# Graph neural network with on-chip edge sorting, message passing and attention

A Trainium2 kernel in raw Bass, and a series of changes to it. Each change is traced through the code, then its result is given.

The kernel sorts the edges by radix passes of 256 digits, gathers and sums messages per edge tile, and then runs node passes that multiply, normalise and activate node rows. `sort_pass` works in `ITERS` trips over `SLOTS` = 4 slots: the vector engine builds one-hot digits, the tensor engine counts them in PSUM, and gpsimd scatters the records to DRAM. `node_pass` handles batches of 768 rows in two alternating buffer sets, with sync loading, the tensor engine transposing and multiplying, the scalar and vector engines finishing rows, and gpsimd storing. Inside a block, order across engines comes from semaphores wrapped in `Counter`, whose `at` adds a base that `close` moves on. Dependent steps on one engine are ordered by explicit waits as well, for instance through `link`.

## The inputs

The reference program's inputs, by name, type and shape:

~~~text
x: float32 [50000, 256]
src: int32 [25000]
dst: int32 [25000]
edge_type_16: int32 [25000]
edge_weight: float32 [25000]
L0_gnn_W_l: float32 [256, 256]
L0_gnn_b_l: float32 [256]
L0_gnn_W_r: float32 [256, 256]
L1_gnn_W1: float32 [16, 64, 4, 4]
L1_gnn_root1: float32 [256, 256]
L1_gnn_bias1: float32 [256]
L1_gnn_W2: float32 [16, 64, 4, 4]
L1_gnn_root2: float32 [256, 256]
L1_gnn_bias2: float32 [256]
L2_gnn_W: float32 [256, 256]
L2_gnn_b: float32 [256]
L3_gnn_W1: float32 [256, 256]
L3_gnn_b1: float32 [256]
L3_gnn_W2: float32 [256, 256]
L3_gnn_att_src: float32 [256]
L3_gnn_att_dst: float32 [256]
L3_gnn_b2: float32 [256]
~~~

## The kernel

This version passes the check below. Parts that the changes do not touch are left out, as marked.

~~~python
from contextlib import ExitStack
import concourse.bass as bass
from concourse import mybir
F32 = mybir.dt.float32
BF16 = mybir.dt.bfloat16
I32 = mybir.dt.int32
ALU = mybir.AluOpType
ACT = mybir.ActivationFunctionType
AX = mybir.AxisListType
P = 128
SLOTS = 4
R = 6
PAIRS = R // 2
EPS = 1e-5
FAR = 1000000.0
RELS = 16
class Counter:
    def __init__(self, sem):
        self.sem = sem
        self.base = 0
    def at(self, n):
        return n + self.base
    def close(self, steps):
        self.base += steps
def gnn_kernel(nc, A, out):
    x_in = A["x"]
    N, D = x_in.shape
    E = A["src"].shape[0]
    T = -(-E // P)
    EP = P * T
    FULLP = E // T
    RESTE = E - FULLP * T
    assert D == 256 and T % SLOTS == 0 and N < 256 * 256
    ITERS = T // SLOTS
    AUX = 4
    DW = D + AUX
    HEAD = N + 1
    AGGR = -(-(HEAD + P) // P) * P
    BATCH = P * R
    NBATCH = N // BATCH
    PEEL = NBATCH % 2
    LOOPS = NBATCH // 2
    REST = N - NBATCH * BATCH
    assert 0 < REST <= P
    NT = NBATCH * R + 1
    C2 = D // P
    ctx = ExitStack()
    with ctx:
        def sb(name, shape, dt=F32, stack=ctx):
            return stack.enter_context(nc.sbuf_tensor(name, shape, dt))
        def counter(name):
            return Counter(ctx.enter_context(nc.semaphore(name)))
        def dram(name, shape, dt=F32):
            return nc.dram_tensor(name, shape, dt, kind="Internal").ap()
# ... lines 55 to 98 left out
        ed.inhead = sb("inhead", [P, T])
        ed.intail = sb("intail", [P, T])
        ed.back = sb("back", [P, P])
        ed.dst = sb("dst_idx", [P, T], I32)
        ed.rel = sb("rel", [P, T])
        w_rel = sb("w_rel", [P, T])
        rel_hot = sb("rel_hot", [96, T * P], BF16)
        aux = sb("aux", [P, T, AUX])
        load = [counter(f"load{i}") for i in range(4)]
        stored = [counter(f"stored{i}") for i in range(3)]
        idx_ready = [counter(f"idx_ready{k}") for k in range(SLOTS)]
        gathered = [counter(f"gathered{k}") for k in range(SLOTS)]
        gathered2 = [counter(f"gathered_b{k}") for k in range(SLOTS)]
        scattered = [counter(f"scattered{k}") for k in range(SLOTS)]
        msg_ready = [counter(f"msg_ready{k}") for k in range(SLOTS)]
        acc_ready = [counter(f"acc_ready{k}") for k in range(SLOTS)]
        row_ready = [counter(f"row_ready{k}") for k in range(SLOTS)]
        relw_ready = [counter(f"relw_ready{k}") for k in range(SLOTS)]
        prod_ready = [counter(f"prod_ready{k}") for k in range(SLOTS)]
        turned = [counter(f"turned{k}") for k in range(SLOTS)]
        turned_sb = [counter(f"turned_sb{k}") for k in range(SLOTS)]
        product = [counter(f"product{k}") for k in range(SLOTS)]
        pre_ready = [counter(f"pre_ready{k}") for k in range(SLOTS)]
        batch_done = [counter(f"batch_done{k}") for k in range(2)]
        batch_out = [counter(f"batch_out{k}") for k in range(2)]
# ... lines 124 to 131 left out
        def link(eng, ins):
            chain.close(1)
            ins.then_inc(chain.sem, 1)
            eng.wait_ge(chain.sem, chain.base)
        with ExitStack() as tmp:
# ... lines 137 to 147 left out
            tp = tmp.enter_context(nc.psum_tensor("tp", [P, 4, 512], F32))
            bc = tmp.enter_context(nc.psum_tensor("bc", [P, 2, 512], F32))
# ... lines 150 to 155 left out
            def _(sp):
                loads = 0
                for i, n in enumerate(("L0_gnn_W_l", "L0_gnn_W_r")):
                    sp.dma_start(w_raw[:, i], A[n].rearrange("(c p) n -> p c n", p=P)).then_inc(load[0].sem, 16)
                    loads += 1
                for n, src in plain.items():
                    sp.dma_start(mats[n][:, :, :], A[src].rearrange("(c p) n -> p c n", p=P)).then_inc(load[0].sem, 16)
                    loads += 1
                for i, n in enumerate(("L3_gnn_att_src", "L3_gnn_att_dst")):
                    for c in range(C2):
                        sp.dma_start(att_col[:, i, c:c + 1], A[n][c * P:(c + 1) * P].rearrange("(p a) -> p a", a=1)).then_inc(load[0].sem, 16)
                        loads += 1
                sp.dma_start(b_l2[:, :], A["L2_gnn_b"].rearrange("(a d) -> a d", a=1).broadcast_to([P, D])).then_inc(load[0].sem, 16)
                sp.dma_start(b_g1[:, :], A["L3_gnn_b1"].rearrange("(a d) -> a d", a=1).broadcast_to([P, D])).then_inc(load[0].sem, 16)
                loads += 2
                for i in range(4):
                    for k in range(3):
                        sp.dma_start(b_raw[k:k + 1, i, :], b_dram[i].rearrange("(a d) -> a d", a=1)).then_inc(load[0].sem, 16)
                        loads += 1
                sp.wait_ge(pool_step.sem, 1)
                for i, n in enumerate(("L1_gnn_W1", "L1_gnn_W2")):
                    for k in range(3):
                        for j in range(4):
                            sp.dma_start(rel_raw[32 * k:32 * k + RELS, i, j * D:(j + 1) * D].rearrange("r (b o) -> r b o", o=4),
                                         A[n].rearrange("r b i o -> i r b o")[j]).then_inc(load[1].sem, 16)
                load[0].close(16 * loads)
                load[1].close(16 * 24)
            @block.gpsimd
            def _(pool):
                pool.memset(rel_raw[:, :, :], 0.0).then_inc(pool_step.sem, 1)
                pool.memset(ones[:, :], 1.0)
                pool.memset(onesb[:, :], 1.0)
                pool.memset(eps_col[:, 0:1], EPS / 4)
                pool.memset(eps_col[:, 1:2], EPS)
                pool.memset(zero_b[:, :], 0.0)
                pool.iota(iota[:, :], [[1, D]], base=0, channel_multiplier=0, allow_small_or_imprecise_dtypes=True)
                pool.iota(rel_iota[:, :], [[0, 3], [1, 32]], base=0, channel_multiplier=0, allow_small_or_imprecise_dtypes=True)
                pool.iota(part[:, :], [[0, 1]], base=0, channel_multiplier=1, allow_small_or_imprecise_dtypes=True).then_inc(pool_step.sem, 1)
                pool.wait_ge(pool_step.sem, 2)
                pool.affine_select(ident[:, :], ones[:, :], [[-1, P]], ALU.is_equal, 0.0, base=0, channel_multiplier=1)
                pool.affine_select(identb[:, :], onesb[:, :], [[-1, P]], ALU.is_equal, 0.0, base=0, channel_multiplier=1)
                pool.affine_select(lower[:, :], ones[:, :], [[1, P]], ALU.is_gt, 0.0, base=0, channel_multiplier=-1)
                pool.affine_select(lowerb[:, :], onesb[:, :], [[1, P]], ALU.is_gt, 0.0, base=0, channel_multiplier=-1)
                pool.affine_select(upper[:, :], ones[:, :], [[-1, P]], ALU.is_gt, 0.0, base=0, channel_multiplier=1).then_inc(pool_step.sem, 1)
            pool_step.close(3)
            @block.vector
            def _(dve):
# ... lines 203 to 214 left out
                ready.close(1)
                dve.nop().then_inc(ready.sem, 1)
                link(dve, dve.tensor_copy(b_part[:, 0], b_raw[:, :, :]))
                link(dve, dve.tensor_tensor(b_raw[:, :, :], b_raw[:, :, :], b_part[:, 0], ALU.subtract))
# ... lines 219 to 245 left out
            def _(pe):
                pe.wait_ge(ready.sem, ready.base)
                done = chain.base - 2 - 6
                srcs = (lambda j, c: w_raw[:, 0, j, c * P:(c + 1) * P],
                        lambda j, c: w_raw[:, 1, j, c * P:(c + 1) * P],
                        lambda j, c: mats["g2"][:, j, c * P:(c + 1) * P])
                for i, s in enumerate(srcs):
                    if i:
                        pe.wait_ge(chain.sem, done + 2 * i)
                    for j in range(C2):
                        for c in range(C2):
                            ins = pe.transpose(tp[:, c, j * P:(j + 1) * P], s(j, c), ident[:, :])
                    ins.then_inc(pe_step.sem, 1)
                pe.wait_ge(chain.sem, done + 6)
                for i in range(2):
                    for c in range(C2):
                        ins = pe.matmul(bc[:, i, 0:D], att_bc[:, i, c, :], w2t[:, c, :], start=(c == 0), stop=(c == C2 - 1))
                ins.then_inc(pe_step.sem, 1)
                pe_step.close(4)
        def sort_pass(name, read, digit, write):
            with ExitStack() as tmp:
                rec = sb(f"rec_{name}", [P, T, 4], F32, tmp)
                raw = sb(f"raw_{name}", [P, 3, T], I32, tmp)
                key = sb(f"key_{name}", [P, T], I32, tmp)
                dig_i = sb(f"digi_{name}", [P, T], I32, tmp)
                dig = sb(f"dig_{name}", [P, T], F32, tmp)
                hot = sb(f"hot_{name}", [P, SLOTS, D], BF16, tmp)
                hist = sb(f"hist_{name}", [P, D], BF16, tmp)
                total = sb(f"total_{name}", [P, D], F32, tmp)
                place = sb(f"place_{name}", [P, D], F32, tmp)
                junk = sb(f"junk_{name}", [P, D], F32, tmp)
                rank = sb(f"rank_{name}", [P, SLOTS], F32, tmp)
                to = sb(f"to_{name}", [P, SLOTS], I32, tmp)
                out_rec = sb(f"outrec_{name}", [P, SLOTS, 4], F32, tmp)
                ph = tmp.enter_context(nc.psum_tensor(f"ph_{name}", [P, 3, 512], F32))
                n_load = 1 if read is None else 2 * len(read)
                chain0 = {}
                block = tmp.enter_context(nc.Block())
                @block.sync
                def _(sp):
                    if read is None:
                        sp.dma_start(rec[:, :, :].rearrange("p t f -> p (t f)"),
                                     sorted_lo[1:EP + 1, :].rearrange("(p t) f -> p (t f)", p=P)).then_inc(load[0].sem, 16)
                    else:
                        sp.wait_ge(ready.sem, ready.at(1))
                        for i, src in enumerate(read):
                            sp.dma_start(raw[0:FULLP, i, :], src[0:FULLP * T].rearrange("(p t) -> p t", t=T)).then_inc(load[0].sem, 16)
                            sp.dma_start(raw[FULLP:FULLP + 1, i, 0:RESTE], src[FULLP * T:E].rearrange("(a t) -> a t", a=1)).then_inc(load[0].sem, 16)
                load[0].close(16 * n_load)
                n_read = 0 if read is None else len(read)
                @block.vector
                def _(dve):
                    if read is not None:
                        dve.memset(raw[:, 1:3, :], 0)
                        dve.memset(rec[:, :, 3:4], 0.0)
                        dve.memset(raw[:, 0, :], N).then_inc(ready.sem, 1)
                    dve.wait_ge(load[0].sem, load[0].base)
                    for i in range(3 if read is not None else 0):
                        link(dve, dve.tensor_copy(rec[:, :, i], raw[:, i, :]))
                    link(dve, dve.tensor_copy(key[:, :], rec[:, :, 0]))
                    op, by = (ALU.bitwise_and, 255) if digit == 0 else (ALU.logical_shift_right, 8)
                    link(dve, dve.tensor_scalar(dig_i[:, :], key[:, :], by, None, op))
                    link(dve, dve.tensor_copy(dig[:, :], dig_i[:, :]))
                    with dve.Fori(0, ITERS) as i:
                        for k in range(SLOTS):
                            dve.wait_ge(product[k].sem, product[k].at(i))
                            dve.tensor_scalar(hot[:, k, :], iota[:, :], dig[:, bass.ds(i * SLOTS + k, 1)], None, ALU.is_equal).then_inc(msg_ready[k].sem, 1)
                    dve.wait_ge(pe_step.sem, pe_step.at(1))
                    link(dve, dve.tensor_copy(hist[:, :], ph[:, 0, 0:D]))
                    chain0["hist"] = chain.base
                    dve.wait_ge(pe_step.sem, pe_step.at(2))
                    link(dve, dve.tensor_copy(total[:, :], ph[:, 2, 0:D]))
                    link(dve, dve.tensor_tensor_scan(place[:, :], ones[:, 0:1].broadcast_to([P, D]), total[:, :], 0.0, ALU.mult, ALU.add))
                    link(dve, dve.tensor_tensor(place[:, :], place[:, :], total[:, :], ALU.subtract))
                    link(dve, dve.tensor_tensor(place[:, :], place[:, :], ph[:, 1, 0:D], ALU.add))
                    with dve.Fori(0, ITERS) as i:
                        for k in range(SLOTS):
                            before_k = acc_ready[(k - 1) % SLOTS]
                            dve.tensor_scalar(hot[:, k, :], iota[:, :], dig[:, bass.ds(i * SLOTS + k, 1)], None, ALU.is_equal).then_inc(turned[k].sem, 1)
                            dve.wait_ge(turned[k].sem, turned[k].at(i + 1))
                            dve.wait_ge(before_k.sem, before_k.at(i + (k > 0)))
                            dve.scalar_tensor_tensor(junk[:, :], place[:, :], 1.0, hot[:, k, :], ALU.mult, ALU.mult, accum_out=rank[:, k:k + 1]).then_inc(turned_sb[k].sem, 1)
                            dve.wait_ge(turned_sb[k].sem, turned_sb[k].at(i + 1))
                            dve.tensor_tensor(place[:, :], place[:, :], hot[:, k, :], ALU.add).then_inc(acc_ready[k].sem, 1)
                            dve.wait_ge(scattered[k].sem, scattered[k].at(i * 16))
                            dve.tensor_copy(out_rec[:, k, :], rec[:, bass.ds(i * SLOTS + k, 1), :].rearrange("p a f -> p (a f)"))
                            dve.tensor_scalar(to[:, k:k + 1], rank[:, k:k + 1], 1.0, None, ALU.add).then_inc(row_ready[k].sem, 1)
                if read is not None:
                    ready.close(1)
                @block.tensor
                def _(pe):
                    pe.matmul(ph[:, 0, 0:D], identb[:, :], zero_b[:, :], start=True, stop=False)
                    with pe.Fori(0, ITERS) as i:
                        for k in range(SLOTS):
                            pe.wait_ge(msg_ready[k].sem, msg_ready[k].at(i + 1))
                            pe.matmul(ph[:, 0, 0:D], identb[:, :], hot[:, k, :], start=False, stop=False).then_inc(product[k].sem, 1)
                    pe.matmul(ph[:, 0, 0:D], identb[:, :], zero_b[:, :], start=False, stop=True).then_inc(pe_step.sem, 1)
                    pe.wait_ge(chain.sem, chain0["hist"])
                    pe.matmul(ph[:, 1, 0:D], lowerb[:, :], hist[:, :], start=True, stop=True)
                    pe.matmul(ph[:, 2, 0:D], onesb[:, :], hist[:, :], start=True, stop=True).then_inc(pe_step.sem, 1)
                @block.gpsimd
                def _(pool):
                    with pool.Fori(0, ITERS) as i:
                        for k in range(SLOTS):
                            pool.wait_ge(row_ready[k].sem, row_ready[k].at(i + 1))
                            pool.nop(nofuse=True)
                            pool.indirect_dma_start(
                                out=write[:, :], out_offset=bass.IndirectOffsetOnAxis(ap=to[:, k:k + 1], axis=0),
                                in_=out_rec[:, k, :], in_offset=None, bounds_check=EP, oob_is_err=False).then_inc(scattered[k].sem, 16)
                    for k in range(SLOTS):
                        pool.wait_ge(scattered[k].sem, scattered[k].at(16 * ITERS))
                for k in range(SLOTS):
                    product[k].close(ITERS); msg_ready[k].close(ITERS); acc_ready[k].close(ITERS)
                    turned[k].close(ITERS); turned_sb[k].close(ITERS); row_ready[k].close(ITERS)
                    scattered[k].close(16 * ITERS)
                pe_step.close(2)
        with ExitStack() as tmp:
            zeros = sb("zeros", [P, 28 * DW], F32, tmp)
            edge_key = sb("edge_key", [1, 4], F32, tmp)
            block = tmp.enter_context(nc.Block())
            Q = AGGR // P
            assert Q % 28 == 0
            @block.vector
            def _(dve):
                dve.memset(edge_key[:, :], -1.0)
                dve.memset(zeros[:, :], 0.0).then_inc(ready.sem, 1)
            @block.sync
            def _(sp):
                sp.wait_ge(ready.sem, ready.at(1))
                for a, w in ((agg_d, DW), (agg_s, D)):
                    v = a.rearrange("(p q r) d -> q p (r d)", p=P, r=28)
                    for q in range(Q // 28):
                        sp.dma_start(v[q], zeros[:, 0:28 * w]).then_inc(cleared.sem, 16)
                for a in (by_dst, by_src):
                    for r in (0, EP + 1):
                        sp.dma_start(a[r:r + 1, :], edge_key[:, :]).then_inc(cleared.sem, 16)
                sp.wait_ge(cleared.sem, cleared.at(16 * (2 * (Q // 28) + 4)))
            cleared.close(16 * (2 * (Q // 28) + 4))
            ready.close(1)
# ... lines 385 to 388 left out
        def prepare(o, src_dram, name, with_rel):
            C = RELS + 1 if with_rel else 1
            with ExitStack() as tmp:
# ... lines 392 to 404 left out
                V = sb("V_" + name, [P, C, T], F32, tmp)
# ... lines 406 to 408 left out
                ph = tmp.enter_context(nc.psum_tensor("ph_" + name, [P, 2, 512], F32))
                pc = tmp.enter_context(nc.psum_tensor("pc_" + name, [P, 2, 512], F32))
# ... lines 411 to 413 left out
                def _(sp):
                    for t_, r0 in ((prv, 0), (rec, 1), (nxt, 2)):
                        sp.dma_start(t_[:, :, :].rearrange("p t f -> p (t f)"),
                                     src_dram[r0:r0 + EP, :].rearrange("(p t) f -> p (t f)", p=P)).then_inc(load[0].sem, 16)
# ... lines 418 to 481 left out
                def _(pe):
                    pe.wait_ge(chain.sem, marks["diag"])
                    pe.matmul(ph[:, 0, 0:P], ones[:, :], diag[:, 0, :], start=True, stop=True)
                    pe.matmul(ph[:, 1, 0:P], ones[:, :], diag[:, 1, :], start=True, stop=True).then_inc(pe_step.sem, 1)
                    pe.wait_ge(chain.sem, marks["runs"])
                    pe.matmul(pc[:, 0, 0:C], o.carry[:, :], runs[:, 0, :], start=True, stop=True)
                    pe.matmul(pc[:, 1, 0:C], back[:, :], runs[:, 1, :], start=True, stop=True).then_inc(pe_step.sem, 1)
# ... lines 489 to 491 left out
        def before_slot(c, k, i):
            q = c[(k - 2) % SLOTS]
            return q.sem, q.at(i + (k >= 2))
        def next_tile(i, k):
            return (i, k + 1) if k + 1 < SLOTS else (i + 1, 0)
# ... lines 497 to 506 left out
        def edge_pass(name, o, table, tw, agg, aw, weight, matrix=None, bias=None, rel=None, with_aux=False):
            n_pe = 3 if matrix is not None else 1
            with ExitStack() as tmp:
# ... lines 510 to 515 left out
                ps = tmp.enter_context(nc.psum_tensor("ps_" + name, [P, 8, 512], F32))
# ... lines 517 to 557 left out
                def _(sp):
                    for k in range(SLOTS):
                        sp.wait_ge(scattered[k].sem, scattered[k].at(16 * ITERS))
                    sp.dma_start(headrow[:, :], agg[HEAD:HEAD + P, :]).then_inc(load[0].sem, 16)
# ... lines 562 to 662 left out
                def _(pe):
# ... lines 664 to 669 left out
                    def multiply(i, k):
                        pe.wait_ge(*before_slot(row_ready, k, i))
                        pe.wait_ge(turned_sb[k].sem, turned_sb[k].at(i + 1))
                        for c in range(C2):
                            ins = pe.matmul(out_ps[:, k % 2, :], accT[:, k % 2, c * P:(c + 1) * P], matrix[:, c, :],
                                            start=(c == 0), stop=(c == C2 - 1))
                        ins.then_inc(product[k].sem, 1)
                    def spread(i, k):
                        pe.wait_ge(*before_slot(prod_ready, k, i))
                        for h in range(2):
                            ins = pe.matmul(rel_ps[:, 2 * (k % 2) + h, :], rel_hot[:, bass.ds((i * SLOTS + k) * P, P)],
                                            rel[:, h * 512:(h + 1) * 512], start=True, stop=True)
                        ins.then_inc(relw_ready[k].sem, 1)
                    def block_sum(i, k):
                        pe.wait_ge(*before_slot(acc_ready, k, i))
                        pe.wait_ge(prod_ready[k].sem, prod_ready[k].at(i + 1))
                        for j in range(4):
                            ins = pe.matmul(out_ps[:, k % 2, :], ident[:, :], prod[:, k % 2, j * D:(j + 1) * D], start=(j == 0), stop=(j == 3))
                        ins.then_inc(product[k].sem, 1)
                    if matrix is not None:
                        all_tiles(pe, turn, multiply)
                    elif rel is not None:
                        all_tiles(pe, spread, block_sum)
                    pe.wait_ge(acc_ready[SLOTS - 1].sem, acc_ready[SLOTS - 1].at(ITERS))
                    if matrix is not None:
                        pe.wait_ge(row_ready[SLOTS - 2].sem, row_ready[SLOTS - 2].at(ITERS))
                    pe.matmul(ps[:, 2, 0:aw], o.carry[:, :], acc[:, SLOTS - 1, :], start=True, stop=True).then_inc(pe_step.sem, 1)
                    if matrix is not None:
                        pe.wait_ge(turned_sb[SLOTS - 2].sem, turned_sb[SLOTS - 2].at(ITERS))
                        pe.wait_ge(chain.sem, marks["carried"])
                        for c in range(C2):
                            ins = pe.transpose(ps[:, 0, c * P:(c + 1) * P], carried[:, c * P:(c + 1) * P], ident[:, :])
                        ins.then_inc(pe_step.sem, 1)
                        pe.wait_ge(row_ready[SLOTS - 1].sem, row_ready[SLOTS - 1].at(ITERS))
                        pe.wait_ge(act_step.sem, act_step.at(1))
                        for c in range(C2):
# ... lines 706 to 724 left out
        def node_pass(name, ins, outs, kind, matrix=None, bias=None):
            ninp = len(ins)
            n_store = 2 if kind == "gcn" else 1
            after_norm = kind in ("sage", "rgcn2", "conv", "gat")
            with ExitStack() as tmp:
                inp = [[sb(f"in{j}{s}_{name}", [P, R, w], F32, tmp) for j, (_, w) in enumerate(ins)] for s in range(2)]
                outb = [sb(f"out{s}_{name}", [P, R, outs[0][1]], F32, tmp) for s in range(2)]
                pre = [sb(f"pre{s}_{name}", [P, R, D], F32, tmp) for s in range(2)] if kind in ("gcn", "gat") else None
                u = [sb(f"u{s}_{name}", [P, R, D], F32, tmp) for s in range(2)]
                stats = sb(f"stats_{name}", [P, 2, R, 6], F32, tmp)
                mv = sb(f"mv_{name}", [P, 2, R, 2], F32, tmp)
                scale = sb(f"scale_{name}", [P, 2, R, 2], F32, tmp)
                attb = sb(f"attb_{name}", [P, 2, R, 2], F32, tmp)
                own = sb(f"own_{name}", [P, 2, R], F32, tmp)
                dev = sb(f"dev_{name}", [P, 2, R], F32, tmp)
                junk = sb(f"junk_{name}", [P, 2, R, 2, D], BF16, tmp) if kind == "gcn" else None
                xT = sb(f"xT_{name}", [P, PAIRS, 512], F32, tmp)
                ps = tmp.enter_context(nc.psum_tensor("ps_" + name, [P, 8, 512], F32))
                turn_ps, out_ps = ps[:, 0:PAIRS, :], ps[:, PAIRS:2 * PAIRS, :]
                eps = eps_col[:, 0:1] if kind == "sage" else eps_col[:, 1:2]
                block = tmp.enter_context(nc.Block())
                def view(a, n, pp, r):
                    if pp == P:
                        return a[0:NBATCH * BATCH, :].rearrange("(n p r) d -> n p (r d)", p=P, r=R)[n]
                    return a[NBATCH * BATCH:N, :]
                def batches(eng, body):
                    with eng.Fori(0, LOOPS) as i:
                        for s in range(2):
# ... lines 753 to 759 left out
                def _(sp):
                    def body(i, s, n, pp, r):
                        sp.wait_ge(batch_done[s].sem, batch_done[s].at(i))
                        sp.nop(nofuse=True)
                        for j, (a, w) in enumerate(ins):
                            sp.dma_start(inp[s][j][0:pp, 0:r, :].rearrange("p r d -> p (r d)"), view(a, n, pp, r)).then_inc(load[s].sem, 16)
                    batches(sp, body)
                @block.gpsimd
                def _(pool):
                    def body(i, s, n, pp, r):
                        pool.wait_ge(batch_out[s].sem, batch_out[s].at(i + 1))
                        pool.nop(nofuse=True)
                        pool.dma_start(view(outs[0][0], n, pp, r), outb[s][0:pp, 0:r, :].rearrange("p r d -> p (r d)")).then_inc(stored[s].sem, 16)
                        if kind == "gcn":
                            pool.dma_start(view(att, n, pp, r), attb[0:pp, s, 0:r, :].rearrange("p r d -> p (r d)")).then_inc(stored[s].sem, 16)
                    batches(pool, body)
                    for s in range(2):
                        pool.wait_ge(stored[s].sem, stored[s].at(16 * n_store * total[s]))
                def pairs(r):
                    return [(g, min(2, r - 2 * g)) for g in range(-(-r // 2))]
                if matrix is not None:
                    @block.tensor
                    def _(pe):
                        def body(i, s, n, pp, r):
                            if pre is None:
                                pe.wait_ge(load[s].sem, load[s].at((i + 1) * (16 * ninp)))
                            src = inp[s][1] if pre is None else pre[s]
                            for g, m in pairs(r):
                                if pre is not None:
                                    pe.wait_ge(pre_ready[g].sem, pre_ready[g].at(n + 1))
                                pe.wait_ge(turned_sb[g].sem, turned_sb[g].at(n))
                                for q in range(m):
                                    for c in range(C2):
                                        z = (2 * q + c) * P
                                        ins_ = pe.transpose(turn_ps[:, g, z:z + pp], src[0:pp, 2 * g + q, c * P:(c + 1) * P], ident[0:pp, 0:pp])
                                ins_.then_inc(turned[g].sem, 1)
                            for g, m in pairs(r):
                                pe.wait_ge(row_ready[g].sem, row_ready[g].at(n))
                                pe.wait_ge(turned_sb[g].sem, turned_sb[g].at(n + 1))
                                for q in range(m):
                                    if bias is not None:
                                        pe.matmul(out_ps[0:pp, g, q * D:(q + 1) * D], onesb[0:3, 0:pp], bias[:, :], start=True, stop=False)
                                    for c in range(C2):
                                        z = (2 * q + c) * P
                                        ins_ = pe.matmul(out_ps[0:pp, g, q * D:(q + 1) * D], xT[:, g, z:z + pp], matrix[:, c, :],
                                                         start=(bias is None and c == 0), stop=(c == C2 - 1))
                                ins_.then_inc(product[g].sem, 1)
                        batches(pe, body)
                @block.scalar
                def _(act):
                    def body(i, s, n, pp, r):
                        if matrix is not None:
                            for g, m in pairs(r):
                                act.wait_ge(turned[g].sem, turned[g].at(n + 1))
                                act.wait_ge(product[g].sem, product[g].at(n))
                                if pp == P:
                                    ins_ = act.copy(xT[:, g, 0:m * D], turn_ps[:, g, 0:m * D])
                                else:
                                    ins_ = act.copy(xT[:, g, 0:m * D].rearrange("p (z q) -> p z q", q=P)[:, :, 0:pp],
                                                    turn_ps[:, g, 0:m * D].rearrange("p (z q) -> p z q", q=P)[:, :, 0:pp])
                                ins_.then_inc(turned_sb[g].sem, 1)
                        if after_norm:
                            act.wait_ge(relw_ready[1].sem, relw_ready[1].at(n + 1))
                            act.activation(dev[0:pp, s, 0:r], mv[0:pp, s, 0:r, 1], ACT.Sqrt, bias=eps[0:pp, :]).then_inc(deviation.sem, 1)
                        act.wait_ge(stored[s].sem, stored[s].at(i * (16 * n_store)))
                        act.wait_ge(acc_ready[s].sem, acc_ready[s].at(i + 1))
                        if after_norm:
                            for q in range(r):
                                ins_ = act.activation(outb[s][0:pp, q, 0:D], u[s][0:pp, q, :], ACT.Identity,
                                                      bias=scale[0:pp, s, q, 1:2], scale=scale[0:pp, s, q, 0:1])
                        else:
                            ins_ = act.activation(outb[s][0:pp, 0:r, :], u[s][0:pp, 0:r, :], ACT.Relu)
                        ins_.then_inc(batch_out[s].sem, 1)
                    batches(act, body)
                    if kind == "sage":
                        act.wait_ge(acc_ready[1].sem, acc_ready[1].at(total[1]))
                        act.activation(cnt_nodes[:, :], cnt_nodes[:, :], ACT.Sqrt, bias=ones[:, 0:1]).then_inc(act_step.sem, 1)
                        act_step.close(1)
                @block.vector
                def _(dve):
                    def body(i, s, n, pp, r):
                        ag, us = inp[s][0], u[s]
                        dve.wait_ge(load[s].sem, load[s].at((i + 1) * (16 * ninp)))
                        dve.wait_ge(batch_out[s].sem, batch_out[s].at(i))
                        if kind in ("gcn", "conv"):
                            dve.wait_ge(stored[s].sem, stored[s].at(i * (16 * n_store)))
                        if kind == "gat":
                            dve.tensor_scalar(own[0:pp, s, 0:r], ag[0:pp, 0:r, D + 1], -1.0, 1.0, ALU.mult, ALU.add).then_inc(own_step.sem, 1)
# ... lines 848 to 852 left out
                        if kind in ("gcn", "gat"):
                            for g, m in pairs(r):
                                for q in range(2 * g, 2 * g + m):
                                    w = dinv[0:pp, bass.ds(n * R + q, 1)] if kind == "gcn" else own[0:pp, s, q:q + 1]
                                    ins_ = dve.scalar_tensor_tensor(pre[s][0:pp, q, :], inp[s][1][0:pp, q, 0:D], w, ag[0:pp, q, 0:D], ALU.mult, ALU.add)
                                ins_.then_inc(pre_ready[g].sem, 1)
                        for g, m in pairs(r):
                            a, b = 2 * g, 2 * g + m
                            o_ps = out_ps[0:pp, g, 0:m * D].rearrange("p (r d) -> p r d", d=D)
                            if matrix is not None:
                                dve.wait_ge(product[g].sem, product[g].at(n + 1))
                            if kind == "sage":
                                dve.tensor_tensor(us[0:pp, a:b, :], o_ps, ag[0:pp, a:b, 0:D], ALU.add).then_inc(row_ready[g].sem, 1)
                                dve.wait_ge(row_ready[g].sem, row_ready[g].at(n + 1))
                                ins_ = dve.scalar_tensor_tensor(us[0:pp, a:b, :], us[0:pp, a:b, :], 0.0, inp[s][1][0:pp, a:b, 0:D], ALU.max, ALU.add)
                            elif kind == "rgcn1":
                                ins_ = dve.tensor_tensor(us[0:pp, a:b, :], o_ps, ag[0:pp, a:b, 0:D], ALU.add)
                                ins_.then_inc(row_ready[g].sem, 1)
                                continue
                            elif kind == "rgcn2":
                                dve.tensor_tensor(us[0:pp, a:b, :], o_ps, ag[0:pp, a:b, 0:D], ALU.add).then_inc(row_ready[g].sem, 1)
                                dve.wait_ge(row_ready[g].sem, row_ready[g].at(n + 1))
                                ins_ = dve.tensor_tensor(us[0:pp, a:b, :], us[0:pp, a:b, :], inp[s][2][0:pp, a:b, 0:D], ALU.add)
                            elif kind == "conv":
                                ins_ = dve.tensor_tensor(us[0:pp, a:b, :], inp[s][1][0:pp, a:b, 0:D], ag[0:pp, a:b, 0:D], ALU.add)
                            elif kind == "gcn":
                                for q in range(a, b):
                                    ins_ = dve.scalar_tensor_tensor(us[0:pp, q, :], o_ps[:, q - a, :], dinv[0:pp, bass.ds(n * R + q, 1)],
                                                                    b_g1[0:pp, :], ALU.mult, ALU.add)
                                ins_.then_inc(row_ready[g].sem, 1)
                                dve.wait_ge(row_ready[g].sem, row_ready[g].at(n + 1))
                                for q in range(a, b):
                                    for j, v in ((0, va), (1, vb)):
                                        ins_ = dve.scalar_tensor_tensor(junk[0:pp, s, q, j, :], us[0:pp, q, :], 0.0, v[0:pp, :], ALU.max, ALU.mult,
                                                                        accum_out=attb[0:pp, s, q, j:j + 1])
                                continue
                            elif kind == "gat":
                                ins_ = dve.scalar_tensor_tensor(us[0:pp, a:b, :], o_ps, 0.0, inp[s][2][0:pp, a:b, 0:D], ALU.max, ALU.add)
                                ins_.then_inc(row_ready[g].sem, 1)
                            ins_.then_inc(msg_ready[g].sem, 1) if kind != "gat" else None
                            c = msg_ready[g] if kind != "gat" else row_ready[g]
                            dve.wait_ge(c.sem, c.at(n + 1))
                            for q in range(a, b):
                                ins_ = dve.bn_stats(stats[0:pp, s, q, :], us[0:pp, q, :])
                            if b == r:
                                ins_.then_inc(relw_ready[0].sem, 1)
                        if after_norm:
                            dve.wait_ge(relw_ready[0].sem, relw_ready[0].at(n + 1))
                            dve.nop(nofuse=True)
                            for q in range(r):
                                ins_ = dve.bn_aggr(mv[0:pp, s, q, :], stats[0:pp, s, q, :])
                            ins_.then_inc(relw_ready[1].sem, 1)
                            dve.wait_ge(relw_ready[1].sem, relw_ready[1].at(n + 1))
                            dve.wait_ge(deviation.sem, deviation.at(n + 1))
                            dve.nop(nofuse=True)
                            dve.reciprocal(scale[0:pp, s, 0:r, 0], dev[0:pp, s, 0:r]).then_inc(relw_ready[2].sem, 1)
                            dve.wait_ge(relw_ready[2].sem, relw_ready[2].at(n + 1))
                            if kind == "conv":
                                dve.tensor_copy(outb[s][0:pp, 0:r, D], dinv[0:pp, bass.ds(n * R, r)])
# ... lines 912 to 916 left out
                        else:
                            ins_.then_inc(acc_ready[s].sem, 1)
                        dve.wait_ge(acc_ready[s].sem, acc_ready[s].at(i + 1))
                        dve.sem_inc(batch_done[s].sem, 1)
                    if kind == "sage":
# ... lines 922 to 949 left out
        def one_hot_relations():
            with ExitStack() as tmp:
                hot = sb("hot_rel", [P, SLOTS, 96], BF16, tmp)
                ps = tmp.enter_context(nc.psum_tensor("ps_rel", [P, SLOTS, 1024], BF16))
                block = tmp.enter_context(nc.Block())
                @block.vector
                def _(dve):
                    with dve.Fori(0, ITERS) as i:
                        for k in range(SLOTS):
                            dve.wait_ge(turned[k].sem, turned[k].at(i))
                            dve.tensor_scalar(hot[:, k, :], rel_iota[:, :], ed.rel[:, bass.ds(i * SLOTS + k, 1)], None, ALU.is_equal).then_inc(msg_ready[k].sem, 1)
                @block.tensor
                def _(pe):
                    with pe.Fori(0, ITERS) as i:
                        for k in range(SLOTS):
                            pe.wait_ge(turned_sb[k].sem, turned_sb[k].at(i))
                            pe.wait_ge(msg_ready[k].sem, msg_ready[k].at(i + 1))
                            pe.transpose(ps[0:96, k, 0:P], hot[:, k, :], identb[:, :]).then_inc(turned[k].sem, 1)
                @block.scalar
                def _(act):
                    with act.Fori(0, ITERS) as i:
                        for k in range(SLOTS):
                            act.wait_ge(turned[k].sem, turned[k].at(i + 1))
                            act.copy(rel_hot[:, bass.ds((i * SLOTS + k) * P, P)], ps[0:96, k, 0:P]).then_inc(turned_sb[k].sem, 1)
# ... lines 974 to 976 left out
        def attention():
            BIG = 1e30
            with ExitStack() as tmp:
# ... lines 980 to 986 left out
                ps = tmp.enter_context(nc.psum_tensor("ps_att", [P, 4, 512], F32))
# ... lines 988 to 990 left out
                def _(pool):
                    with pool.Fori(0, ITERS) as i:
                        for k in range(SLOTS):
                            pool.wait_ge(idx_ready[k].sem, idx_ready[k].at(i + 1))
                            pool.nop(nofuse=True)
                            for j in range(2):
                                pool.indirect_dma_start(
                                    out=rowa[:, k, j, :], out_offset=None, in_=att[:, :],
                                    in_offset=bass.IndirectOffsetOnAxis(ap=gidx[:, k, j:j + 1], axis=0),
                                    bounds_check=N - 1, oob_is_err=False).then_inc(gathered[k].sem, 16)
# ... lines 1001 to 1059 left out
                def _(act):
                    act.wait_ge(chain.sem, marks["sub"])
                    act.activation(e[:, :], e[:, :], ACT.Exp).then_inc(act_step.sem, 1)
                    act.activation(es_[:, :], es_[:, :], ACT.Exp).then_inc(act_step.sem, 1)
                @block.tensor
                def _(pe):
                    pe.wait_ge(chain.sem, marks["diag"])
                    for j in range(2):
                        ins = pe.matmul(ps[:, j, 0:P], ones[:, :], diag[:, j, :], start=True, stop=True)
                    ins.then_inc(pe_step.sem, 1)
                    pe.wait_ge(chain.sem, marks["sums"])
                    pe.matmul(ps[:, 2, 0:1], ed.carry[:, :], f[:, T - 1:T], start=True, stop=True, skip_group_check=True)
                    pe.matmul(ps[:, 2, 1:2], ed.back[:, :], b[:, 0:1], start=True, stop=True, skip_group_check=True).then_inc(pe_step.sem, 1)
# ... lines 1073 to 1091 left out
_INS = ["x", "src", "dst", "edge_type_16", "L0_gnn_W_l", "L0_gnn_b_l", "L0_gnn_W_r", "L1_gnn_W1", "L1_gnn_root1",
        "L1_gnn_bias1", "L1_gnn_W2", "L1_gnn_root2", "L1_gnn_bias2", "L2_gnn_W", "L2_gnn_b", "L3_gnn_W1",
        "L3_gnn_b1", "L3_gnn_W2", "L3_gnn_att_src", "L3_gnn_att_dst", "L3_gnn_b2"]
def kernel(**inputs):
# ... lines 1096 to 1101 left out
    for name in _INS:
        a = _np.ascontiguousarray(inputs[name])
        arrays[f"in_{name}_dram"] = a
        aps[name] = nc.dram_tensor(f"in_{name}_dram", a.shape, _mybir.dt.from_np(a.dtype), kind="ExternalInput").ap()
    out = nc.dram_tensor("out_0_dram", inputs["x"].shape, _mybir.dt.float32, kind="ExternalOutput").ap()
# ... lines 1107 to 1110 left out
~~~

## The check

Each version is built for the chip and then run in the instruction-level simulator with its race detector on. The run must end, and the outputs must be finite and agree with the reference within bounds. A version can fail by a data race (a PSUM bank conflict among them), a semaphore race, a deadlock, NaN or inf, wrong values, a read of memory that it has not written, or a refusal by the build. The simulator fills memory that was never written with NaN and refuses most reads of bytes that still belong to an earlier tile.

## Change 1, to the kernel above

This one passes the check and is taken as given; a later change starts from it.

~~~diff
--- before.py
+++ after.py
@@ -108,7 +108,6 @@
         stored = [counter(f"stored{i}") for i in range(3)]
         idx_ready = [counter(f"idx_ready{k}") for k in range(SLOTS)]
         gathered = [counter(f"gathered{k}") for k in range(SLOTS)]
-        gathered2 = [counter(f"gathered_b{k}") for k in range(SLOTS)]
         scattered = [counter(f"scattered{k}") for k in range(SLOTS)]
         msg_ready = [counter(f"msg_ready{k}") for k in range(SLOTS)]
         acc_ready = [counter(f"acc_ready{k}") for k in range(SLOTS)]
@@ -262,7 +261,7 @@
                         ins = pe.matmul(bc[:, i, 0:D], att_bc[:, i, c, :], w2t[:, c, :], start=(c == 0), stop=(c == C2 - 1))
                 ins.then_inc(pe_step.sem, 1)
                 pe_step.close(4)
-        def sort_pass(name, read, digit, write):
+        def sort_pass(name, columns, digit, target):
             with ExitStack() as tmp:
                 rec = sb(f"rec_{name}", [P, T, 4], F32, tmp)
                 raw = sb(f"raw_{name}", [P, 3, T], I32, tmp)
@@ -278,29 +277,28 @@
                 to = sb(f"to_{name}", [P, SLOTS], I32, tmp)
                 out_rec = sb(f"outrec_{name}", [P, SLOTS, 4], F32, tmp)
                 ph = tmp.enter_context(nc.psum_tensor(f"ph_{name}", [P, 3, 512], F32))
-                n_load = 1 if read is None else 2 * len(read)
+                n_load = 1 if columns is None else 2 * len(columns)
                 chain0 = {}
                 block = tmp.enter_context(nc.Block())
                 @block.sync
                 def _(sp):
-                    if read is None:
+                    if columns is None:
                         sp.dma_start(rec[:, :, :].rearrange("p t f -> p (t f)"),
                                      sorted_lo[1:EP + 1, :].rearrange("(p t) f -> p (t f)", p=P)).then_inc(load[0].sem, 16)
                     else:
                         sp.wait_ge(ready.sem, ready.at(1))
-                        for i, src in enumerate(read):
+                        for i, src in enumerate(columns):
                             sp.dma_start(raw[0:FULLP, i, :], src[0:FULLP * T].rearrange("(p t) -> p t", t=T)).then_inc(load[0].sem, 16)
                             sp.dma_start(raw[FULLP:FULLP + 1, i, 0:RESTE], src[FULLP * T:E].rearrange("(a t) -> a t", a=1)).then_inc(load[0].sem, 16)
                 load[0].close(16 * n_load)
-                n_read = 0 if read is None else len(read)
                 @block.vector
                 def _(dve):
-                    if read is not None:
+                    if columns is not None:
                         dve.memset(raw[:, 1:3, :], 0)
                         dve.memset(rec[:, :, 3:4], 0.0)
                         dve.memset(raw[:, 0, :], N).then_inc(ready.sem, 1)
                     dve.wait_ge(load[0].sem, load[0].base)
-                    for i in range(3 if read is not None else 0):
+                    for i in range(3 if columns is not None else 0):
                         link(dve, dve.tensor_copy(rec[:, :, i], raw[:, i, :]))
                     link(dve, dve.tensor_copy(key[:, :], rec[:, :, 0]))
                     op, by = (ALU.bitwise_and, 255) if digit == 0 else (ALU.logical_shift_right, 8)
@@ -330,7 +328,7 @@
                             dve.wait_ge(scattered[k].sem, scattered[k].at(i * 16))
                             dve.tensor_copy(out_rec[:, k, :], rec[:, bass.ds(i * SLOTS + k, 1), :].rearrange("p a f -> p (a f)"))
                             dve.tensor_scalar(to[:, k:k + 1], rank[:, k:k + 1], 1.0, None, ALU.add).then_inc(row_ready[k].sem, 1)
-                if read is not None:
+                if columns is not None:
                     ready.close(1)
                 @block.tensor
                 def _(pe):
@@ -350,7 +348,7 @@
                             pool.wait_ge(row_ready[k].sem, row_ready[k].at(i + 1))
                             pool.nop(nofuse=True)
                             pool.indirect_dma_start(
-                                out=write[:, :], out_offset=bass.IndirectOffsetOnAxis(ap=to[:, k:k + 1], axis=0),
+                                out=target[:, :], out_offset=bass.IndirectOffsetOnAxis(ap=to[:, k:k + 1], axis=0),
                                 in_=out_rec[:, k, :], in_offset=None, bounds_check=EP, oob_is_err=False).then_inc(scattered[k].sem, 16)
                     for k in range(SLOTS):
                         pool.wait_ge(scattered[k].sem, scattered[k].at(16 * ITERS))
@@ -359,6 +357,9 @@
                     turned[k].close(ITERS); turned_sb[k].close(ITERS); row_ready[k].close(ITERS)
                     scattered[k].close(16 * ITERS)
                 pe_step.close(2)
+        primed_dma = [*scattered, *stored[0:2]]
+        primed = [c for group in (idx_ready, msg_ready, acc_ready, row_ready, turned, turned_sb, product,
+                                  pre_ready, relw_ready, prod_ready, batch_done, batch_out) for c in group]
         with ExitStack() as tmp:
             zeros = sb("zeros", [P, 28 * DW], F32, tmp)
             edge_key = sb("edge_key", [1, 4], F32, tmp)
@@ -369,6 +370,18 @@
             def _(dve):
                 dve.memset(edge_key[:, :], -1.0)
                 dve.memset(zeros[:, :], 0.0).then_inc(ready.sem, 1)
+            @block.gpsimd
+            def _(pool):
+                pool.wait_ge(ready.sem, ready.at(1))
+                for c in primed_dma:
+                    pool.dma_start(sorted_lo[0:1, :], edge_key[:, :]).then_inc(c.sem, 16)
+                    pool.wait_ge(c.sem, 16)
+                    c.close(16)
+            @block.scalar
+            def _(act):
+                for c in primed:
+                    act.sem_inc(c.sem, 1)
+                    c.close(1)
             @block.sync
             def _(sp):
                 sp.wait_ge(ready.sem, ready.at(1))
~~~

## Change 2, on top of change 1

~~~diff
--- before.py
+++ after.py
@@ -357,9 +357,6 @@
                     turned[k].close(ITERS); turned_sb[k].close(ITERS); row_ready[k].close(ITERS)
                     scattered[k].close(16 * ITERS)
                 pe_step.close(2)
-        primed_dma = [*scattered, *stored[0:2]]
-        primed = [c for group in (idx_ready, msg_ready, acc_ready, row_ready, turned, turned_sb, product,
-                                  pre_ready, relw_ready, prod_ready, batch_done, batch_out) for c in group]
         with ExitStack() as tmp:
             zeros = sb("zeros", [P, 28 * DW], F32, tmp)
             edge_key = sb("edge_key", [1, 4], F32, tmp)
@@ -370,18 +367,6 @@
             def _(dve):
                 dve.memset(edge_key[:, :], -1.0)
                 dve.memset(zeros[:, :], 0.0).then_inc(ready.sem, 1)
-            @block.gpsimd
-            def _(pool):
-                pool.wait_ge(ready.sem, ready.at(1))
-                for c in primed_dma:
-                    pool.dma_start(sorted_lo[0:1, :], edge_key[:, :]).then_inc(c.sem, 16)
-                    pool.wait_ge(c.sem, 16)
-                    c.close(16)
-            @block.scalar
-            def _(act):
-                for c in primed:
-                    act.sem_inc(c.sem, 1)
-                    c.close(1)
             @block.sync
             def _(sp):
                 sp.wait_ge(ready.sem, ready.at(1))
~~~

The change removes the lists `primed_dma` and `primed` and the gpsimd and scalar bodies that raised those counters once before the sort passes. Two things are to be checked: whether every wait on those counters is right with a base of 0 at the first sort pass, and whether no later read touches `sorted_lo[0:1, :]`, which those bodies wrote.

`Counter` starts with `self.base = 0`, and `at(n)` returns `n + self.base`. The removed bodies raised semaphore and base together, by 16 for six counters and by 1 for 44, so both fall back by equal amounts. In `sort_pass`, `product[k].at(i)` is then 0 on the first trip and passes while the slot of `hot` is free; each later trip needs one more increment from the matmul. `msg_ready[k].at(i + 1)` needs i + 1 DVE increments, and `scattered[k].at(i * 16)` needs 16 per earlier scatter. The closes of `ITERS` and `16 * ITERS` equal what one pass adds, so base 0 is right.

The sort load reads `sorted_lo[1:EP + 1, :]`, and scatter targets are rank plus 1.0, so row 0 is not addressed there. `prepare` reads rows 0 to EP + 1 of `src_dram`. Both border rows are written by `for a in (by_dst, by_src):`. The removed DMAs filled only row 0 of `sorted_lo`, never row EP + 1, so that tensor could not serve `prepare` in the version it starts from either. Row 0 is not needed.

Verdict: it passes the check.

Result: the version passed the check.

## Change 3, to the kernel above

~~~diff
--- before.py
+++ after.py
@@ -359,6 +359,9 @@
                     turned[k].close(ITERS); turned_sb[k].close(ITERS); row_ready[k].close(ITERS)
                     scattered[k].close(16 * ITERS)
                 pe_step.close(2)
+        primed_dma = [*scattered, *stored[0:2]]
+        primed = [c for group in (idx_ready, msg_ready, acc_ready, row_ready, turned, turned_sb, product,
+                                  pre_ready, relw_ready, prod_ready, batch_done, batch_out) for c in group]
         with ExitStack() as tmp:
             zeros = sb("zeros", [P, 28 * DW], F32, tmp)
             edge_key = sb("edge_key", [1, 4], F32, tmp)
@@ -369,6 +372,18 @@
             def _(dve):
                 dve.memset(edge_key[:, :], -1.0)
                 dve.memset(zeros[:, :], 0.0).then_inc(ready.sem, 1)
+            @block.gpsimd
+            def _(pool):
+                pool.wait_ge(ready.sem, ready.at(1))
+                for c in primed_dma:
+                    pool.dma_start(sorted_lo[0:1, :], edge_key[:, :]).then_inc(c.sem, 16)
+                    pool.wait_ge(c.sem, 16)
+                    c.close(16)
+            @block.scalar
+            def _(act):
+                for c in primed:
+                    act.sem_inc(c.sem, 1)
+                    c.close(1)
             @block.sync
             def _(sp):
                 sp.wait_ge(ready.sem, ready.at(1))
~~~

The change raises each semaphore in `primed_dma` by 16 through a small DMA and each in `primed` by 1 through `act.sem_inc`, and moves the `Counter` base of each to match. Two things are to be checked: whether every later wait on these semaphores includes the moved base, and whether the repeated DMAs into `sorted_lo[0:1, :]` are ordered against each other and all other accesses of that row.

Each raise is paired with a `close` of the same size: 16 for the six counters in `primed_dma`, 1 for the 44 in `primed`. `at(n)` returns `n + self.base`, so `product[k].at(i)` begins at 1 and `scattered[k].at(i * 16)` at 16, just what the raise left. `msg_ready[k].at(i + 1)` begins at 2: one from `act.sem_inc` and one from the DVE, so a raise never stands in for a producer. `idx_ready[k].at(i + 1)`, `pre_ready[g].at(n + 1)`, `prod_ready[k].at(i + 1)`, `batch_done[s].at(i)` and `batch_out[s].at(i + 1)` shift likewise. The waits keep their meaning.

The pool loop follows every DMA with `pool.wait_ge(c.sem, 16)`. The Trainium skill's page "DMA: Bandwidth & Descriptors" says that the full 16 means all data has landed. The six writes of row 0 therefore go one at a time, and the last has landed before gpsimd moves on. Their source is guarded by `ready.at(1)`, as in the sync body. The sort load starts at row 1 and scatter rows are rank plus 1.0, so row 0 stays clear of both.

Verdict: it passes the check.

Result: the version passed the check.

## Change 4, to the kernel above

~~~diff
--- before.py
+++ after.py
@@ -737,7 +737,7 @@
                 attb = sb(f"attb_{name}", [P, 2, R, 2], F32, tmp)
                 own = sb(f"own_{name}", [P, 2, R], F32, tmp)
                 dev = sb(f"dev_{name}", [P, 2, R], F32, tmp)
-                junk = sb(f"junk_{name}", [P, 2, R, 2, D], BF16, tmp) if kind == "gcn" else None
+                junk = sb(f"junk_{name}", [P, D], F32, tmp)
                 xT = sb(f"xT_{name}", [P, PAIRS, 512], F32, tmp)
                 ps = tmp.enter_context(nc.psum_tensor("ps_" + name, [P, 8, 512], F32))
                 turn_ps, out_ps = ps[:, 0:PAIRS, :], ps[:, PAIRS:2 * PAIRS, :]
@@ -883,7 +883,7 @@
                                 dve.wait_ge(row_ready[g].sem, row_ready[g].at(n + 1))
                                 for q in range(a, b):
                                     for j, v in ((0, va), (1, vb)):
-                                        ins_ = dve.scalar_tensor_tensor(junk[0:pp, s, q, j, :], us[0:pp, q, :], 0.0, v[0:pp, :], ALU.max, ALU.mult,
+                                        ins_ = dve.scalar_tensor_tensor(junk[0:pp, :], us[0:pp, q, :], 0.0, v[0:pp, :], ALU.max, ALU.mult,
                                                                         accum_out=attb[0:pp, s, q, j:j + 1])
                                 continue
                             elif kind == "gat":
~~~

The change makes `junk` in `node_pass` one `[P, D]` F32 buffer, allocated for every kind, in place of a BF16 buffer with a separate region per `s`, `q` and `j`. Two things are to be checked: whether successive `scalar_tensor_tensor` writes to the same `junk` bytes are ordered as the race detector requires, and whether every kind's `node_pass` allocations still fit in SBUF.

In the `gcn` branch the loops `for q in range(a, b):` and `for j, v in ((0, va), (1, vb)):` issue four `scalar_tensor_tensor` instructions for a full pair, twelve for a batch of R = 6. Each now writes `junk[0:pp, :]`, the same 1,024 bytes per partition. The last wait ahead of them is on `row_ready[g]`, which orders `us` and cannot cover the `junk` writes that follow it. At q = 0 the `va` instruction writes `junk`; the `vb` instruction follows with no increment and no wait between, and writes it again. `sort_pass` shows what the detector requires: its `junk` write raises `turned_sb[k]`, and the DVE waits for that before going on. Here the second write races with the first. The wanted sums do not pass through `junk`; they leave through `accum_out` into separate columns of `attb`.

The old buffer took 2·6·2·256·2 = 12,288 bytes per partition in `gcn`. The new one takes 1,024, so the pass that writes it gains 11,264 bytes. The other kinds each add 1,024 bytes for a buffer that the printed lines write only in the `gcn` branch, so space is unlikely to decide. The unordered pair does.

Verdict: it fails with a data race.

Result: the version failed with a data race.

~~~text
RaceCondition: Single-core race (core 0)
WRITE(junk_n4) without proper synchronization with prior op WRITE(junk_n4) which is DVE instruction #12703, but this WRITE is only synchronized with DVE instructions through #12702.
Prior Instruction I-6320 : DVE TensorScalarPtr wait:S[row_ready0]>=R[DVE_tmp_6317] out=[dt.float32@junk_n4_set:[[256, 128], [1, 256]], dt.float32@attb_n4_set:[[24, 128], [1, 1]]] in=[dt.float32@u0_n4_set:[[1536, 128], [1, 256]], 0, dt.float32@va_set:[[256, 128], [1, 256]]] op0=AluOpType.max reverse0=False op1=AluOpType.mult reverse1=False apply_transpose=False is_tensor_scalar_addr=False is_scalar_tensor_tensor=True is_tensor_tensor_scan=False negate_second_output=False 
[cut]
~~~
